# A change to a kernel

A Trainium2 kernel in Tile for eight cores. Each change is traced through the code before it is run; then its result is given, and at the end why.

## The inputs

From the reference program:

~~~python
kernel_name = 'mk_sandwich_d1_jaxref_r8_bdc7f3'
_drawn_inputs = setup_float32
def setup_float32(seed: int=0):
    np.random.seed(seed)
    _w = jnp.asarray
    def _L0_attn_setup():
        import jax, jax.numpy as jnp
        import numpy as np
        B, T, C = (64, 32, 128)
        N_HEAD, HEAD_SIZE, KV_RANK = (16, 64, 128)
        BLOCK_SIZE = 32
        key = jax.random.key(0)
        ks = jax.random.split(key, 5)
        HD = N_HEAD * HEAD_SIZE
        def init(k, shape):
            fan_in = shape[0]
            bound = 1.0 / np.sqrt(fan_in)
            return jax.random.uniform(k, shape, jnp.float32, -bound, bound)
        return {'x': jax.random.normal(ks[0], (B, T, C), jnp.float32), 'w_kv_down': init(ks[1], (C, KV_RANK)), 'w_kv_up': init(ks[2], (KV_RANK, 2 * HD)), 'w_q': init(ks[3], (C, HD)), 'w_out': init(ks[4], (HD, C))}
    _L0_attn_in = _L0_attn_setup()
    def _L0_ffn_setup():
        import jax, jax.numpy as jnp
        import numpy as np
        B, S, D, F, E = (1, 128, 128, 512, 8)
        EPS = 1e-05
        def _sublayer(xs, g, b, W1e, b1e, W2e, b2e):
            mu = jnp.mean(xs, axis=-1, keepdims=True)
            var = jnp.mean(jnp.square(xs - mu), axis=-1, keepdims=True)
            h = (xs - mu) * jax.lax.rsqrt(var + EPS) * g + b
            return xs + jax.nn.relu(h @ W1e.T + b1e) @ W2e.T + b2e
        key = jax.random.key(0)
        ks = jax.random.split(key, 4)
        x = jax.random.normal(ks[0], (B, S, D), jnp.float32)
        centroids = jax.random.normal(ks[1], (E, D), jnp.float32) * 0.1
        gamma = jnp.ones((E, D), jnp.float32)
        beta = jnp.zeros((E, D), jnp.float32)
        W1 = jax.random.normal(ks[2], (E, F, D), jnp.float32) * 0.02
        b1 = jnp.zeros((E, F), jnp.float32)
        W2 = jax.random.normal(ks[3], (E, D, F), jnp.float32) * 0.02
        b2 = jnp.zeros((E, D), jnp.float32)
        return {'x': x, 'centroids': centroids, 'gamma': gamma, 'beta': beta, 'W1': W1, 'b1': b1, 'W2': W2, 'b2': b2}
    _L0_ffn_in = _L0_ffn_setup()
    _d = {'L0_attn_x': _L0_attn_in['x'], 'L0_attn_w_kv_down': _L0_attn_in['w_kv_down'], 'L0_attn_w_kv_up': _L0_attn_in['w_kv_up'], 'L0_attn_w_q': _L0_attn_in['w_q'], 'L0_attn_w_out': _L0_attn_in['w_out'], 'L0_ffn_centroids': _L0_ffn_in['centroids'], 'L0_ffn_gamma': _L0_ffn_in['gamma'], 'L0_ffn_beta': _L0_ffn_in['beta'], 'L0_ffn_W1': _L0_ffn_in['W1'], 'L0_ffn_b1': _L0_ffn_in['b1'], 'L0_ffn_W2': _L0_ffn_in['W2'], 'L0_ffn_b2': _L0_ffn_in['b2']}
    _x0 = _d['L0_attn_x']
    _d['L0_attn_x'] = jax.random.normal(jax.random.fold_in(jax.random.key(0), 1), (32, 256, 128), dtype=_x0.dtype)
    del _x0
    return _d
def setup_float32(seed=0):
    import zlib
    import numpy as np
    out = dict(_drawn_inputs(seed))
    spreads = {'L0_ffn_gamma': (1.0, 0.6),
     'L0_ffn_beta': (0.0, 2.0),
     'L0_ffn_b1': (0.0, 0.755),
     'L0_ffn_b2': (0.0, 0.1)}
    factors = {}
    for name, (base, spread) in spreads.items():
        noise = np.random.default_rng([zlib.crc32(name.encode()), seed]).standard_normal(out[name].shape)
        drawn = base * np.exp(spread * noise) if base else spread * noise
        out[name] = jnp.asarray(drawn.astype(out[name].dtype))
    for name, factor in factors.items():
        out[name] = (out[name] * factor).astype(out[name].dtype)
    return out
def setup_inputs():
    return {k: jnp.asarray(v).astype(jnp.bfloat16) for k, v in setup_float32(0).items()}
~~~

## The kernel

This version passes the check below.

~~~python
import contextlib
import concourse.bass as bass
import concourse.tile as tile
from concourse import mybir
from concourse.kernels.custom_comms.mesh import tile_mesh_allgather_device
F32 = mybir.dt.float32
BF = mybir.dt.bfloat16
ALU = mybir.AluOpType
ACT = mybir.ActivationFunctionType
AX = mybir.AxisListType
EPS = 1e-5
NT = 8
NB = 4
NH = 16
E = 8
N_PA, N_PY = 6, 1
class Buf:
    def __init__(self, cls):
        self.cls, self.users, self.end, self.slot, self.tile = cls, 0, 0.0, None, None
class Op:
    def __init__(self, fn, opts, deps, prio, allocs, uses, tail):
        self.fn, self.opts, self.deps, self.prio = fn, opts, deps, prio
        self.allocs, self.uses, self.tail = allocs, uses, tail
        self.end = self.eng = None
        self.share = 1.0
class Planner:
    def __init__(self, slots):
        self.ops, self.slots = [], slots
    def op(self, fn, opts, deps=(), prio=0.0, allocs=(), uses=(), tail=0.0):
        o = Op(fn, opts, [d for d in deps if d is not None], prio, list(allocs), list(uses), tail)
        for u in o.uses + o.allocs:
            u.users += 1
        self.ops.append(o)
        return o
    @staticmethod
    def lat(src, dst):
        if src == dst:
            return 0.0 if src in ("pe", "x") else 130.0
        return {"pe": 200.0, "x": 0.0, "sp": 0.0}.get(src, 150.0)
    def run(self):
        free = {}
        pool = {c: [0.0] * len(v) for c, v in self.slots.items()}
        held = {c: [False] * len(v) for c, v in self.slots.items()}
        todo = list(self.ops)
        waiting = {id(o): sum(1 for d in o.deps) for o in todo}
        outs = {}
        for o in todo:
            for d in o.deps:
                outs.setdefault(id(d), []).append(o)
        ready = [o for o in todo if waiting[id(o)] == 0]
        left = len(todo)
        ticks = {}
        def cost(e, st, dur):
            return dur * 1.6 if e == "pe" and ticks.get((st + 1954.0) // 3413 - 1, 0.0) < 3060 else dur
        while left:
            cands = []
            for o in ready:
                slot_t = 0.0
                need = {}
                for b in o.allocs:
                    need[b.cls] = need.get(b.cls, 0) + 1
                for c, n in need.items():
                    avail = sorted(t for t, h in zip(pool[c], held[c]) if not h)
                    if len(avail) < n:
                        slot_t = None
                        break
                    slot_t = max(slot_t, avail[n - 1] + 150.0)
                if slot_t is None:
                    continue
                best = None
                for e, dur in o.opts:
                    st = max(free.get(e, 0.0), slot_t)
                    for d in o.deps:
                        st = max(st, d.end + self.lat(d.eng, e))
                    dur = cost(e, st, dur)
                    if best is None or st + dur < best[0] + best[2]:
                        best = (st, e, dur)
                cands.append((best, o))
            first = min(c[0][0] for c in cands)
            (st, e, dur), o = min((c for c in cands if c[0][0] <= first + 100.0), key=lambda c: (c[1].prio, c[0][0]))
            o.eng, o.end = e, st + dur + o.tail
            free[e] = st + dur
            if e == "pe":
                k = (st + 1954.0) // 3413
                ticks[k] = ticks.get(k, 0.0) + o.opts[0][1] / 0.52 * o.share
            for b in o.allocs:
                i = min((i for i in range(len(pool[b.cls])) if not held[b.cls][i]), key=lambda i: pool[b.cls][i])
                held[b.cls][i] = True
                b.slot = self.slots[b.cls][i]
                b.index = i
            o.fn(e)
            for b in o.uses + o.allocs:
                b.users -= 1
                b.end = max(b.end, o.end)
                if b.users == 0:
                    held[b.cls][b.index] = False
                    pool[b.cls][b.index] = b.end
            ready.remove(o)
            left -= 1
            for n in outs.get(id(o), ()):
                waiting[id(n)] -= 1
                if waiting[id(n)] == 0:
                    ready.append(n)
        return max(free.values())
def input_shard_spec():
    return {"L0_attn_x": (("core_a", "core_b", "hbm"), None, None)}
def kernel(tc, ins, outs):
    nc = tc.nc
    P = 128
    x_d = ins["L0_attn_x"]
    nc.scalar.preload_act_table_set("natural_log_exp_and_others")
    cp = tc.sbuf_pool(name="const", bufs=1)
    wk = tc.sbuf_pool(name="work", bufs=3)
    with cp as const, wk as work, tc.sbuf_pool(name="stat", bufs=3) as stat, tc.sbuf_pool(name="evp", bufs=2) as evp, tc.sbuf_pool(name="pp", bufs=6) as ppool, \
            contextlib.ExitStack() as stack:
        slots = {c: [stack.enter_context(pool(name="%s%d" % (c, i), bufs=1)) for i in range(n)]
                 for c, n, pool in (("pa", N_PA, tc.psum_pool), ("py", N_PY, tc.psum_pool), ("po", 1, tc.psum_pool),
                                    ("pp", 6, tc.sbuf_pool), ("hid", 4, tc.sbuf_pool), ("hm", 12, tc.sbuf_pool),
                                    ("yn", 2, tc.sbuf_pool), ("yT", 2, tc.sbuf_pool))}
        xb = const.tile([P, NT, P], BF, name="xb")
        xv = x_d[:, :, :].rearrange("b (p t) c -> p b (t c)", t=2)
        nc.sync.dma_start(out=xb[:, 0:2, :].rearrange("p t c -> p (t c)"), in_=xv[:, 0, :])
        wkd = const.tile([P, P], BF, name="wkd")
        nc.scalar.dma_start(out=wkd[:], in_=ins["L0_attn_w_kv_down"][:, :])
        wq = const.tile([P, 1024], BF, name="wq")
        nc.sync.dma_start(out=wq[:], in_=ins["L0_attn_w_q"][:, :])
        wkv = const.tile([P, 2048], BF, name="wkv")
        for i in range(2):
            nc.scalar.dma_start(out=wkv[:, i * 1024:(i + 1) * 1024], in_=ins["L0_attn_w_kv_up"][:, i * 1024:(i + 1) * 1024])
        nc.sync.dma_start(out=xb[:, 2:8, :].rearrange("p (b t) c -> p b (t c)", t=2), in_=xv[:, 1:4, :])
        won = const.tile([P, 8, P], BF, name="won")
        nc.sync.dma_start(out=won[:], in_=ins["L0_attn_w_out"][:, :].rearrange("(ch p) o -> p ch o", p=P))
        sm = const.tile([24, P], BF, name="sm")
        nc.sync.dma_start(out=sm[0:8, :], in_=ins["L0_ffn_gamma"][:, :])
        nc.sync.dma_start(out=sm[8:16, :], in_=ins["L0_ffn_beta"][:, :])
        cen = const.tile([E, P], BF, name="cen")
        nc.sync.dma_start(out=cen[:], in_=ins["L0_ffn_centroids"][:, :])
        b1n = const.tile([P, 512], BF, name="b1n")
        nc.gpsimd.memset(b1n[:], 0.0)
        nc.sync.dma_start(out=b1n[0:E, :], in_=ins["L0_ffn_b1"][:, :])
        b2n = const.tile([P, P], BF, name="b2n")
        nc.gpsimd.memset(b2n[:], 0.0)
        nc.sync.dma_start(out=b2n[0:E, :], in_=ins["L0_ffn_b2"][:, :])
        woT = const.tile([P, 1, 1024], BF, name="woT")
        for i in range(2):
            nc.sync.dma_start_transpose(out=woT[:, :, i * 512:(i + 1) * 512], in_=ins["L0_attn_w_out"][i * 512:(i + 1) * 512, :])
        W1T = const.tile([P, E, 512], BF, name="W1T")
        for e in range(E):
            nc.sync.dma_start_transpose(out=W1T[:, e:e + 1, :], in_=ins["L0_ffn_W1"][e, :, :])
        W2T = const.tile([P, E, 4, P], BF, name="W2T")
        for e in range(E):
            nc.sync.dma_start_transpose(out=W2T[:, e, :, :], in_=ins["L0_ffn_W2"][e, :, :])
        ones = const.tile([P, P], F32, name="ones")
        nc.gpsimd.memset(ones[:], 1.0)
        idb = const.tile([P, P], BF, name="idb")
        nc.gpsimd.affine_select(out=idb[:], in_=ones[:], pattern=[[-1, P]], compare_op=ALU.is_equal, fill=0.0, base=0, channel_multiplier=1)
        V = const.tile([P, NT, NH, 65], BF, name="V")
        nc.gpsimd.memset(V[:, :, :, 64:65], 1.0)
        eps_t = const.tile([P, 1], F32, name="eps_t")
        nc.gpsimd.memset(eps_t[:], EPS)
        pl = Planner(slots)
        op = pl.op
        def cols(*n):
            return sum(max(28.0, 0.52 * k) for k in n)
        def copy_to(e, out, in_):
            if e == "a":
                nc.scalar.copy(out, in_)
            else:
                nc.vector.tensor_copy(out, in_)
        def evac_opts(n, fast=False):
            return [("a", 58 + 0.833 * n), ("d", 68 + (0.52 if fast else 1.04) * n)]
        def at(t):
            return op(lambda e: None, [("x", 0.0)], prio=-1e9, tail=t)
        cn = [0]
        def sb(shape, dt=F32):
            cn[0] += 1
            return const.tile(shape, dt, name="t%d" % cn[0])
        def psum(buf, shape, dt=F32):
            buf.tile = buf.slot.tile(shape, dt, name="ps")
            return buf.tile
        d_x0, d_wkd, d_wq, d_wk, d_wv, d_x, d_won = [at(t) for t in (2300, 2600, 3400, 4300, 5000, 6200, 7700)]
        d_woT = at(10300)
        d_W1T = [at(11100 + 1154 * e) for e in range(E)]
        d_W2T = [at(20300 + 1154 * e) for e in range(E)]
        xnT = sb([P, 1024], BF)
        latT = sb([P, 1024], BF)
        QT = sb([P, 8, 1024], BF)
        KT = sb([P, 8, 1024], BF)
        yns, yTs = [Buf("yn") for b in range(NB)], [Buf("yT") for b in range(NB)]
        x1 = sb([P, NT, P])
        sc = sb([P, NT, E])
        rcs = sb([P, NB, 8, 4, 1])
        sx = sb([P, NT, E])
        wo = sb([P, 8, 136], BF)
        W1p = sb([P, E, 512], BF)
        hhs = [sb([P, 2, P], BF) for b in range(NB)]
        ohbs = [sb([P, 2, P], BF) for b in range(NB)]
        for b in range(NB):
            nc.gpsimd.memset(ohbs[b][:], 0.0)
            nc.gpsimd.memset(hhs[b][:, :, 0:1], 1.0)
        desc = sb([P, 1, E])
        for e in range(E):
            nc.gpsimd.memset(desc[:, :, e:e + 1], float(E - e))
        ev = sb([P, P], BF)
        nc.gpsimd.iota(ev[:], pattern=[[0, P]], base=0, channel_multiplier=1, allow_small_or_imprecise_dtypes=True)
        B = sb([P, P], BF)
        nc.gpsimd.tensor_copy(B[:], idb[:])
        nc.gpsimd.memset(B[0:1, :], -1.0)
        nc.gpsimd.memset(B[:, 0:1], 0.0)
        Z = sb([P, E, P], BF)
        nc.gpsimd.memset(Z[:], 0.0)
        nc.gpsimd.tensor_copy(Z[:, :, 0:1], idb[:, 0:E].rearrange("p (e o) -> p e o", o=1))
        d_c = at(2600)
        def stats(src, n, deps, prio, uses=()):
            st, mv = sb([P, n, 6]), sb([P, n, 2])
            def f(e):
                for t in range(n):
                    nc.vector.bn_stats(out=st[:, t, :], in_=src(t))
                for t in range(n):
                    nc.vector.bn_aggr(out=mv[:, t, :], in_=st[:, t, :])
            return mv, op(f, [("d", 280 * n + 60)], deps, prio, uses=uses)
        def rsqrt(out, in_, bias, deps, prio):
            def f(e):
                nc.scalar.activation(out, in_, ACT.Ln, bias=bias)
                nc.scalar.activation(out, out, ACT.Exp, scale=-0.5)
            return op(f, [("a", 430)], deps, prio)
        o_ln, o_q, o_k, o_v = {}, {}, {}, {}
        def ln1(b, prio):
            t0 = 2 * b
            sl = slice(b * 256, b * 256 + 256)
            mv, o = stats(lambda t: xb[:, t0 + t, :], 2, [d_x0 if b == 0 else d_x], prio)
            r, xn = sb([P, 2, 1]), sb([P, 2, P], BF)
            o = rsqrt(r[:], mv[:, :, 1:2], eps_t[:], [o, d_c], prio)
            def apply(e):
                for t in range(2):
                    nc.vector.tensor_scalar(xn[:, t, :], xb[:, t0 + t, :], mv[:, t, 0:1], r[:, t, :], op0=ALU.subtract, op1=ALU.mult)
            o = op(apply, [("d", 450)], [o], prio)
            pa = Buf("pa")
            def tr(e):
                pt = psum(pa, [P, 256], BF)
                for t in range(2):
                    nc.tensor.transpose(pt[:, t * P:(t + 1) * P], xn[:, t, :], idb[:])
            o = op(tr, [("pe", cols(128, 128))], [o], prio, allocs=[pa])
            ox = op(lambda e: copy_to(e, xnT[:, sl].rearrange("q (p t) -> q t p", t=2), pa.tile[:].rearrange("q (t p) -> q t p", t=2)), evac_opts(256), [o], prio, uses=[pa])
            pa2 = Buf("pa")
            o = op(lambda e: nc.tensor.matmul(psum(pa2, [P, 256])[:], wkd[:], xnT[:, sl], start=True, stop=True),
                   [("pe", cols(256))], [ox, d_wkd], prio, allocs=[pa2])
            ol = op(lambda e: copy_to(e, latT[:, sl], pa2.tile[:]), evac_opts(256), [o], prio, uses=[pa2])
            o_ln[b] = (ox, ol)
        def qkv(b, prio, step):
            sl = slice(b * 256, b * 256 + 256)
            ox, ol = o_ln[b]
            k = [0]
            def qk(dst, w, src, h2, deps, book):
                pa = Buf("pa")
                def mm(e):
                    pt = psum(pa, [P, 2, 256])
                    for i in range(2):
                        hp = h2 * 2 + i
                        nc.tensor.matmul(pt[:, i, :], w[:, hp * P:(hp + 1) * P], src[:, sl], start=True, stop=True)
                pr = prio + step * k[0]
                k[0] += 1
                o = op(mm, [("pe", cols(256, 256))], deps, pr, allocs=[pa])
                book[b, h2] = op(lambda e: copy_to(e, dst[:, h2 * 2:h2 * 2 + 2, sl], pa.tile[:]), evac_opts(512), [o], pr, uses=[pa])
            def vv(t, g):
                pa = Buf("pa")
                def mm(e):
                    nc.tensor.matmul(psum(pa, [P, 512])[:], latT[:, t * P:(t + 1) * P], wkv[:, 1024 + g * 512:1024 + (g + 1) * 512], start=True, stop=True)
                pr = prio + step * k[0]
                k[0] += 1
                o = op(mm, [("pe", cols(512))], [ol, d_wv], pr, allocs=[pa])
                o_v[t, g] = op(lambda e: copy_to(e, V[:, t, g * 8:(g + 1) * 8, 0:64], pa.tile[:].rearrange("p (h d) -> p h d", d=64)),
                               evac_opts(512), [o], pr, uses=[pa])
            for h2 in range(4):
                qk(QT, wq, xnT, h2, [ox, d_wq], o_q)
                qk(KT, wkv, latT, h2, [ol, d_wk], o_k)
                if h2 % 2 == 0:
                    for t in (2 * b, 2 * b + 1):
                        vv(t, h2 // 2)
        o_T = {}
        o_rc = []
        def attn(b, prio, step):
            q0, t0 = b * 256, 2 * b
            mults = {}
            def pair(hp):
                pr = prio + step * hp
                s = [Buf("pa"), Buf("pa")]
                pb, yb = Buf("pp"), Buf("py")
                def smm(e):
                    for h in range(2):
                        psum(s[h], [P, 384])
                    for lo, hi, k0 in ((0, 256, 0), (256, 384, 128)):
                        for h in range(2):
                            rows = slice(h * 64, h * 64 + 64)
                            nc.tensor.matmul(s[h].tile[:, lo:hi], KT[rows, hp, q0 + k0:q0 + k0 + 128], QT[rows, hp, q0 + k0:q0 + 256], start=True, stop=True)
                o = op(smm, [("pe", 420.0)], [o_q[b, hp // 2], o_k[b, hp // 2]], pr, allocs=s)
                o.share = 0.48
                def ex(h):
                    if h == 0:
                        pb.tile = pb.slot.tile([P, 2, 3, 128], BF, name="p")
                    nc.scalar.activation(pb.tile[:, h, :, :].rearrange("p a q -> p (a q)"), s[h].tile[:], ACT.Exp, scale=0.125)
                e0 = op(lambda e: ex(0), [("a", 372.0)], [o], pr, allocs=[pb], uses=[s[0]])
                e1 = op(lambda e: ex(1), [("a", 372.0)], [o, e0], pr, uses=[s[1], pb])
                def mask(e):
                    p = pb.tile
                    nc.gpsimd.affine_select(out=p[:, :, 0:3:2, :], in_=p[:, :, 0:3:2, :], pattern=[[0, 2], [0, 2], [1, 128]], compare_op=ALU.is_ge, fill=0.0, base=0, channel_multiplier=-1)
                m = op(mask, [("p", 580.0)], [e0, e1], pr, uses=[pb])
                def pv(e):
                    p = pb.tile
                    y = psum(yb, [P, 2, 2, 65])
                    for h in range(2):
                        hh = hp * 2 + h
                        nc.tensor.matmul(y[:, 0, h, :], p[:, h, 0, :], V[:, t0, hh, :], start=True, stop=True)
                        nc.tensor.matmul(y[:, 1, h, :], p[:, h, 1, :], V[:, t0, hh, :], start=True, stop=False)
                        nc.tensor.matmul(y[:, 1, h, :], p[:, h, 2, :], V[:, t0 + 1, hh, :], start=False, stop=True)
                o = op(pv, [("pe", 6 * 36.0)], [m, o_v[t0, hp // 4], o_v[t0 + 1, hp // 4]], pr, allocs=[yb], uses=[pb])
                rc = rcs[:, b, hp, :, :]
                r = op(lambda e: nc.vector.reciprocal(rc, yb.tile[:, :, :, 64:65].rearrange("p a h o -> p (a h) o")),
                       [("d", 90.0)], [o], pr, uses=[yb])
                o_rc.append(r)
                def mult(e):
                    if hp == 0:
                        yns[b].tile = yns[b].slot.tile([P, 2, 1024], BF, name="yn")
                    nc.vector.tensor_tensor(
                        yns[b].tile[:, :, hp * P:(hp + 1) * P].rearrange("p t (h d) -> p t h d", d=64), yb.tile[:, :, :, 0:64],
                        rc.rearrange("p (a h) o -> p a h o", a=2).to_broadcast([P, 2, 2, 64]), op=ALU.mult)
                mults[hp] = op(mult, [("d", 335.0)], [r] + ([mults[0]] if hp else []), pr, allocs=[yns[b]] if hp == 0 else [],
                               uses=[yb] + ([yns[b]] if hp else []))
                if hp % 4 == 3:
                    for t in range(2):
                        def tr(e, t=t):
                            if hp == 3 and t == 0:
                                yTs[b].tile = yTs[b].slot.tile([P, 8, 2 * P], BF, name="yT")
                            nc.sync.dma_start_transpose(out=yTs[b].tile[:, hp - 3:hp + 1, t * P:(t + 1) * P], in_=yns[b].tile[:, t, (hp - 3) * P:(hp + 1) * P])
                        first = hp == 3 and t == 0
                        o_T[t0 + t, hp // 4] = op(tr, [("sp", 1154.0)], [mults[k] for k in range(hp - 3, hp + 1)] + ([] if first else [o_T[t0, 0]]), pr, tail=1900.0,
                                                  allocs=[yTs[b]] if first else [], uses=[yns[b]] + ([] if first else [yTs[b]]))
            for hp in range(8):
                pair(hp)
        o_set = {}
        def setup_routing(prio):
            mu, cc, chl = sb([E, 1]), sb([E, P]), sb([E, 2, P], BF)
            o = op(lambda e: nc.vector.tensor_reduce(mu[:], cen[:], axis=AX.X, op=ALU.add), [("d", 200.0)], [d_won], prio)
            o = op(lambda e: nc.vector.tensor_scalar(mu[:], mu[:], 1.0 / 128, None, op0=ALU.mult), [("d", 66.0)], [o], prio)
            o = op(lambda e: nc.vector.tensor_scalar(cc[:], cen[:], mu[:], None, op0=ALU.subtract), [("d", 200.0)], [o], prio)
            o = op(lambda e: nc.vector.tensor_copy(chl[:, 0, :], cc[:]), [("d", 130.0)], [o], prio)
            o = op(lambda e: nc.vector.tensor_sub(chl[:, 1, :], cc[:], chl[:, 0, :]), [("d", 200.0)], [o], prio)
            pa, cT = Buf("pa"), sb([P, 2, E], BF)
            def tr(e):
                pt = psum(pa, [P, 2, E], BF)
                for i in range(2):
                    nc.tensor.transpose(pt[:, i, :], chl[:, i, :], idb[0:E, 0:E])
            o = op(tr, [("pe", 250.0)], [o, d_c], prio, allocs=[pa])
            oc = op(lambda e: nc.vector.tensor_copy(cT[:], pa.tile[:]), [("d", 75.0)], [o], prio, uses=[pa])
            xT = sb([P, NT, P], BF)
            pa1, pa2, pa3 = Buf("pa"), Buf("pa"), Buf("pa")
            def trx(e):
                pt = psum(pa1, [P, NT, P], BF)
                for t in range(NT):
                    nc.tensor.transpose(pt[:, t, :], xb[:, t, :], idb[:])
            o = op(trx, [("pe", 500.0)], [d_x, d_c], prio, allocs=[pa1])
            o = op(lambda e: copy_to(e, xT[:], pa1.tile[:]), evac_opts(1024, True), [o], prio, uses=[pa1])
            def dots(e):
                px = psum(pa2, [P, NT, E])
                for t in range(NT):
                    for i in range(2):
                        nc.tensor.matmul(px[:, t, :], xT[:, t, :], cT[:, i, :], start=(i == 0), stop=(i == 1))
            o = op(dots, [("pe", 16 * 28.0)], [o, oc], prio, allocs=[pa2])
            o_set["sx"] = op(lambda e: nc.vector.tensor_copy(sx[:], pa2.tile[:]), [("d", 130.0)], [o], prio, uses=[pa2])
            wm = sb([P, 8, 1])
            o = op(lambda e: nc.vector.tensor_reduce(wm[:], won[:], axis=AX.X, op=ALU.add), [("d", 1130.0)], [d_won], prio)
            o = op(lambda e: nc.vector.tensor_scalar(wm[:], wm[:], 1.0 / 128, None, op0=ALU.mult), [("d", 70.0)], [o], prio)
            o1 = op(lambda e: nc.gpsimd.tensor_tensor(wo[:, :, 0:P], won[:], wm[:].to_broadcast([P, 8, P]), op=ALU.subtract), [("p", 1850.0)], [o], prio + 4)
            def wc(e):
                pw = psum(pa3, [P, 8, E])
                for ch in range(8):
                    for i in range(2):
                        nc.tensor.matmul(pw[:, ch, :], woT[:, 0, ch * P:(ch + 1) * P], cT[:, i, :], start=(i == 0), stop=(i == 1))
            o = op(wc, [("pe", 16 * 28.0)], [oc, d_woT], prio, allocs=[pa3])
            o2 = op(lambda e: nc.vector.tensor_copy(wo[:, :, P:136], pa3.tile[:]), [("d", 130.0)], [o], prio, uses=[pa3])
            o_set["wo"] = (o1, o2)
        def fold(prio, step):
            smT, G = sb([P, 16]), sb([P, E, P], BF)
            pa = Buf("pa")
            o = op(lambda e: nc.tensor.transpose(psum(pa, [P, 16], BF)[:], sm[0:16, :], idb[0:16, 0:16]), [("pe", 150.0)], [d_won, d_c], prio, allocs=[pa])
            o = op(lambda e: nc.vector.tensor_copy(smT[:], pa.tile[:]), [("d", 80.0)], [o], prio, uses=[pa])
            o = op(lambda e: nc.vector.tensor_tensor(G[:], B[:].rearrange("p (o d) -> p o d", o=1).to_broadcast([P, E, P]), smT[:, 0:E].rearrange("p (e o) -> p e o", o=1).to_broadcast([P, E, P]), op=ALU.mult), [("d", 1130.0)], [o], prio)
            og = op(lambda e: nc.vector.tensor_copy(G[:, :, 0:1], smT[:, 8:16].rearrange("p (e o) -> p e o", o=1)), [("d", 75.0)], [o], prio)
            def one(e_):
                pw = Buf("pa")
                def mm(e):
                    pt = psum(pw, [P, 512])
                    nc.tensor.matmul(pt[:], G[:, e_, :], W1T[:, e_, :], start=True, stop=False)
                    nc.tensor.matmul(pt[:], Z[:, e_, :], b1n[:], start=False, stop=True)
                o = op(mm, [("pe", cols(512, 512))], [og, d_W1T[e_]], prio + step * e_, allocs=[pw])
                o_set["w1", e_] = op(lambda e: copy_to(e, W1p[:, e_, :], pw.tile[:]), evac_opts(512), [o], prio + step * e_, uses=[pw])
            for e_ in range(E):
                one(e_)
        state = {}
        def chain(b, prio):
            t0 = 2 * b
            ts = slice(t0, t0 + 2)
            pa = Buf("pa")
            def proj(t):
                if t == 0:
                    psum(pa, [P, 2, 136])
                for ch in range(8):
                    nc.tensor.matmul(pa.tile[:, t, :], yTs[b].tile[:, ch, t:2 * P:2], wo[:, ch, :], start=(ch == 0), stop=(ch == 7))
            o1 = op(lambda e: proj(0), [("pe", 8 * 72.0)], [o_T[t0, 0], o_T[t0, 1], o_T[t0 + 1, 0], o_T[t0 + 1, 1], *o_set["wo"]], prio, allocs=[pa], uses=[yTs[b]])
            o2 = op(lambda e: proj(1), [("pe", 8 * 72.0)], [o1], prio, uses=[pa, yTs[b]])
            mv, o = stats(lambda t: pa.tile[:, t, 0:P], 2, [o1, o2], prio, uses=[pa])
            r = sb([P, 2, 1])
            o = rsqrt(r[:], mv[:, :, 1:2], eps_t[:], [o], prio)
            def res1(e):
                for t in range(2):
                    nc.vector.scalar_tensor_tensor(x1[:, t0 + t, :], in0=pa.tile[:, t, 0:P], scalar=r[:, t, :], in1=xb[:, t0 + t, :], op0=ALU.mult, op1=ALU.add)
            def score(e):
                for t in range(2):
                    nc.vector.scalar_tensor_tensor(sc[:, t0 + t, :], in0=pa.tile[:, t, P:136], scalar=r[:, t, :], in1=sx[:, t0 + t, :], op0=ALU.mult, op1=ALU.add)
            ox = op(res1, [("d", 520.0)], [o], prio, uses=[pa])
            osc = op(score, [("d", 280.0)], [o, o_set["sx"]], prio + 0.5, uses=[pa])
            mv, o = stats(lambda t: x1[:, t0 + t, :], 2, [ox], prio)
            a, rr = sb([P, 2, 2]), sb([P, 2, 2])
            def av(e):
                nc.vector.tensor_scalar(a[:, :, 0:1], mv[:, :, 1:2], EPS, None, op0=ALU.add)
                nc.vector.tensor_scalar(a[:, :, 1:2], mv[:, :, 1:2], 1.0 + EPS, EPS * EPS, op0=ALU.mult, op1=ALU.add)
            oa = op(av, [("d", 140.0)], [o], prio)
            orr = rsqrt(rr[:], a[:], 0.0, [oa], prio)
            mx, m2, oh = sb([P, 2, 1]), sb([P, 2, 1]), sb([P, 2, E])
            ohb, hh = ohbs[b], hhs[b]
            omx = op(lambda e: nc.vector.tensor_reduce(mx[:], sc[:, ts, :], axis=AX.X, op=ALU.max), [("d", 90.0)], [osc], prio + 0.5)
            o = op(lambda e: nc.vector.tensor_tensor(oh[:], sc[:, ts, :], mx[:].to_broadcast([P, 2, E]), op=ALU.is_equal), [("d", 90.0)], [omx], prio)
            o = op(lambda e: nc.vector.tensor_tensor(oh[:], oh[:], desc[:].to_broadcast([P, 2, E]), op=ALU.mult), [("d", 90.0)], [o], prio)
            o = op(lambda e: nc.vector.tensor_reduce(m2[:], oh[:], axis=AX.X, op=ALU.max), [("d", 90.0)], [o], prio)
            o = op(lambda e: nc.vector.tensor_tensor(ohb[:, :, 0:E], oh[:], m2[:].to_broadcast([P, 2, E]), op=ALU.is_equal), [("d", 90.0)], [o], prio)
            p1, ohT = Buf("pa"), sb([P, 256], BF)
            def tr(buf, src):
                pt = psum(buf, [P, 256], BF)
                for t in range(2):
                    nc.tensor.transpose(pt[:, t * P:(t + 1) * P], src[:, t, :], idb[:])
            o = op(lambda e: tr(p1, ohb), [("pe", cols(128, 128))], [o], prio, allocs=[p1])
            oT = op(lambda e: copy_to(e, ohT[:], p1.tile[:]), evac_opts(256, True), [o], prio, uses=[p1])
            p2, eb = Buf("pa"), sb([P, 256], BF)
            o = op(lambda e: nc.tensor.matmul(psum(p2, [P, 256])[:], ev[:], ohT[:], start=True, stop=True), [("pe", cols(256))], [oT], prio, allocs=[p2])
            oeb = op(lambda e: copy_to(e, eb[:], p2.tile[:]), evac_opts(256), [o], prio, uses=[p2])
            def hhat(e):
                for t in range(2):
                    nc.vector.tensor_scalar(hh[:, t, 1:P], x1[:, t0 + t, 1:P], mv[:, t, 0:1], rr[:, t, 1:2], op0=ALU.subtract, op1=ALU.mult)
            o = op(hhat, [("d", 520.0)], [orr], prio)
            p3, hhT = Buf("pa"), sb([P, 256], BF)
            o = op(lambda e: tr(p3, hh), [("pe", cols(128, 128))], [o], prio, allocs=[p3])
            ohh = op(lambda e: copy_to(e, hhT[:], p3.tile[:]), evac_opts(256, True), [o], prio, uses=[p3])
            ar = sb([P, 2, 1])
            o = op(lambda e: nc.vector.tensor_mul(mx[:], mx[:], rr[:, :, 0:1]), [("d", 70.0)], [orr, omx], prio + 5)
            o = op(lambda e: nc.scalar.activation(ar[:], mx[:], ACT.Exp, scale=-1.0), [("a", 100.0)], [o], prio + 5)
            o = op(lambda e: nc.vector.scalar_tensor_tensor(ar[:], in0=ar[:], scalar=1.0, in1=rr[:, :, 0:1], op0=ALU.add, op1=ALU.mult), [("d", 80.0)], [o], prio + 5)
            oar = op(lambda e: nc.vector.reciprocal(ar[:], ar[:]), [("d", 80.0)], [o], prio + 5)
            hm = [Buf("hm") for e_ in range(E)]
            ohm = []
            def eq(e_):
                hm[e_].tile = hm[e_].slot.tile([P, 256], BF, name="hm")
                nc.vector.tensor_scalar(hm[e_].tile[:], eb[:], float(e_), None, op0=ALU.is_equal)
            for e_ in range(E):
                o = op(lambda e, e_=e_: eq(e_), [("d", 136.0)], [oeb], prio + 1 + e_ * 0.1, allocs=[hm[e_]])
                ohm.append(op(lambda e, e_=e_: (nc.vector if e == "d" else nc.gpsimd).tensor_tensor(hm[e_].tile[:], hm[e_].tile[:], hhT[:], op=ALU.mult),
                              [("d", 205.0), ("p", 630.0)] if e_ < 2 or b == NB - 1 else [("p", 630.0)], [o, ohh], prio + 1 + e_ * 0.1, uses=[hm[e_]]))
            state[b] = (a, ar, oar, ohT, oT, hm, ohm, ox)
        res = {}
        def moe(b, prio, step):
            a, ar, oar, ohT, oT, hm, ohm, ox = state[b]
            t0 = 2 * b
            po = Buf("po")
            last = op(lambda e: nc.tensor.matmul(psum(po, [P, 256])[:], b2n[:], ohT[:], start=True, stop=False), [("pe", cols(256))], [oT, d_won], prio, allocs=[po])
            def expert(e_, last):
                hid = Buf("hid")
                rel = []
                def half(f2):
                    pr = prio + step * (2 * e_ + f2)
                    ph = Buf("pa")
                    def mm(e):
                        pt = psum(ph, [P, 2, 256])
                        for i in range(2):
                            fc = f2 * 2 + i
                            nc.tensor.matmul(pt[:, i, :], W1p[:, e_, fc * P:(fc + 1) * P], hm[e_].tile[:], start=True, stop=True)
                    o = op(mm, [("pe", cols(256, 256))], [ohm[e_], o_set["w1", e_]], pr, allocs=[ph], uses=[hm[e_]])
                    def relu(e):
                        if f2 == 0:
                            hid.tile = hid.slot.tile([P, 4, 256], BF, name="h")
                        dst = hid.tile[:, f2 * 2:f2 * 2 + 2, :]
                        if e == "a":
                            nc.scalar.activation(dst, ph.tile[:], ACT.Relu)
                        else:
                            nc.vector.tensor_scalar(dst, ph.tile[:], 0.0, None, op0=ALU.max)
                    rel.append(op(relu, evac_opts(512), [o] + rel, pr, allocs=[hid] if f2 == 0 else [], uses=[ph] + ([hid] if f2 else [])))
                half(0)
                half(1)
                def second(e):
                    for fc in range(4):
                        nc.tensor.matmul(po.tile[:], W2T[:, e_, fc, :], hid.tile[:, fc, :], start=False, stop=(e_ == E - 1 and fc == 3))
                return op(second, [("pe", cols(256, 256, 256, 256))], rel + [last, d_W2T[e_]], prio + step * (2 * e_ + 1), uses=[hid, po])
            for e_ in range(E):
                last = expert(e_, last)
            fin = -500.0
            yo, pt = sb([P, 256], BF), Buf("pa")
            o = op(lambda e: copy_to(e, yo[:], po.tile[:]), evac_opts(256), [last], fin, uses=[po])
            def tr(e):
                psum(pt, [P, 2, P], BF)
                for t in range(2):
                    nc.tensor.transpose(pt.tile[:, t, :], yo[:, t * P:(t + 1) * P], idb[:])
            o = op(tr, [("pe", cols(128, 128))], [o], fin, allocs=[pt])
            fo = sb([P, 2, P])
            def comb(e):
                for t in range(2):
                    nc.vector.scalar_tensor_tensor(fo[:, t, :], in0=pt.tile[:, t, :], scalar=ar[:, t, :], in1=x1[:, t0 + t, :], op0=ALU.mult, op1=ALU.add)
            o = op(comb, [("d", 520.0)], [o, oar, ox], fin, uses=[pt])
            m5, o = stats(lambda t: fo[:, t, :], 2, [o], fin)
            v5 = sb([P, 2, 1])
            o = op(lambda e: nc.vector.scalar_tensor_tensor(v5[:], in0=a[:, :, 0:1], scalar=EPS, in1=m5[:, :, 1:2], op0=ALU.mult, op1=ALU.add), [("d", 80.0)], [o], fin)
            o = rsqrt(v5[:], v5[:], 0.0, [o], fin)
            res[b] = const.tile([P, 2, P], BF, name="res%d" % b)
            def norm(t):
                nc.vector.tensor_scalar(fo[:, t, :], fo[:, t, :], m5[:, t, 0:1], v5[:, t, :], op0=ALU.subtract, op1=ALU.mult)
            def add(e, t):
                (nc.vector if e == "d" else nc.gpsimd).tensor_tensor(res[b][:, t, :], fo[:, t, :], x1[:, t0 + t, :], op=ALU.add)
            for t in range(2):
                q = op(lambda e, t=t: norm(t), [("d", 260.0)], [o], fin)
                op(lambda e, t=t: add(e, t), [("p", 340.0), ("d", 200.0)], [q], fin)
        def send(b):
            every = evp.tile([P, 8, 256], BF, name="every")
            nc.gpsimd.tensor_copy(every[0:1, 0, 0:1], yTs[3].tile[0:1, 7, 255:256])
            tile_mesh_allgather_device(tc, every[:], res[b][:].rearrange("p t c -> p (t c)"), "R p f -> S p R f", replica_groups=[list(range(8))])
            ov = outs[0][:, :, :].rearrange("(r b) (p t) c -> p r b (t c)", r=8, t=2)
            nc.sync.dma_start(out=ov[:, :, b, :], in_=every[:])
        W, MOE_LAG = 14.0, 18.0
        for b in range(NB):
            ln1(b, -100.0 + b if b == 0 else -20.0 + 3 * b)
        setup_routing(3.0)
        fold(20.0, 1.0)
        for b in range(NB):
            qkv(b, -50.0 if b == 0 else (b - 1) * W + 3.0, 1.0)
        for b in range(NB):
            attn(b, b * W, W / 8)
            chain(b, -300.0)
            moe(b, (b + 1) * W + MOE_LAG, W / 16)
        with tc.manual_schedule(engines={mybir.EngineType.PE, mybir.EngineType.Activation, mybir.EngineType.DVE, mybir.EngineType.Pool, mybir.EngineType.SP}):
            pl.run()
        for b in range(NB):
            send(b)
~~~

## The check

Each version is built for the chip and then run in the instruction-level simulator with its race detector on. The run must end, and the outputs must be finite and agree with the reference within bounds. A version can fail by a data race, a semaphore race, a deadlock, NaN or inf, wrong values, a read of memory that it has not written, or a refusal by the build. The simulator fills memory that was never written with NaN and refuses most reads of bytes that still belong to an earlier tile. Tile gives a tile its slot at its first write; tiles of one tag take their slots in the order in which the code first writes them, while other ready work may be reordered; a deadlock over slots is found when the kernel is built.

## Change 1, to the kernel above

~~~diff
--- before.py
+++ after.py
@@ -77,7 +77,7 @@
                         best = (st, e, dur)
                 cands.append((best, o))
             first = min(c[0][0] for c in cands)
-            (st, e, dur), o = min((c for c in cands if c[0][0] <= first + 100.0), key=lambda c: (c[1].prio, c[0][0]))
+            (st, e, dur), o = min((c for c in cands if c[0][0] <= first + 60.0), key=lambda c: (c[1].prio, c[0][0]))
             o.eng, o.end = e, st + dur + o.tail
             free[e] = st + dur
             if e == "pe":
@@ -210,6 +210,8 @@
         Z = sb([P, E, P], BF)
         nc.gpsimd.memset(Z[:], 0.0)
         nc.gpsimd.tensor_copy(Z[:, :, 0:1], idb[:, 0:E].rearrange("p (e o) -> p e o", o=1))
+        onb = sb([P, 1], BF)
+        nc.gpsimd.memset(onb[:], 1.0)
         d_c = at(2600)
         def stats(src, n, deps, prio, uses=()):
             st, mv = sb([P, n, 6]), sb([P, n, 2])
@@ -517,7 +519,8 @@
             v5 = sb([P, 2, 1])
             o = op(lambda e: nc.vector.scalar_tensor_tensor(v5[:], in0=a[:, :, 0:1], scalar=EPS, in1=m5[:, :, 1:2], op0=ALU.mult, op1=ALU.add), [("d", 80.0)], [o], fin)
             o = rsqrt(v5[:], v5[:], 0.0, [o], fin)
-            res[b] = const.tile([P, 2, P], BF, name="res%d" % b)
+            if b not in res:
+                res[b] = const.tile([P, 2, P], BF, name="res%d" % b)
             def norm(t):
                 nc.vector.tensor_scalar(fo[:, t, :], fo[:, t, :], m5[:, t, 0:1], v5[:, t, :], op0=ALU.subtract, op1=ALU.mult)
             def add(e, t):
@@ -531,18 +534,97 @@
             tile_mesh_allgather_device(tc, every[:], res[b][:].rearrange("p t c -> p (t c)"), "R p f -> S p R f", replica_groups=[list(range(8))])
             ov = outs[0][:, :, :].rearrange("(r b) (p t) c -> p r b (t c)", r=8, t=2)
             nc.sync.dma_start(out=ov[:, :, b, :], in_=every[:])
-        W, MOE_LAG = 14.0, 18.0
+        okf = sb([P, 4])
+        nc.gpsimd.memset(okf[:], 0.0)
+        def check():
+            t1 = sb([P, NB * 32])
+            rc = rcs[:].rearrange("p b h a o -> p (b h a o)")
+            def f(e):
+                nc.vector.tensor_scalar(t1[:], rc, 2.0 ** -60, None, op0=ALU.is_ge)
+                nc.vector.scalar_tensor_tensor(t1[:], in0=rc, scalar=2.0 ** 60, in1=t1[:], op0=ALU.is_le, op1=ALU.mult)
+                nc.vector.tensor_reduce(okf[:, 0:1], t1[:], axis=AX.X, op=ALU.min)
+            op(f, [("d", 700.0)], list(o_rc), -250.0)
+        def unsafe_count():
+            okall = const.tile([P, 8, 4], F32, name="okall")
+            nc.gpsimd.tensor_copy(okall[0:1, 0, 0:1], yTs[3].tile[0:1, 7, 255:256])
+            tile_mesh_allgather_device(tc, okall[:].rearrange("p r f -> p r f"), okf[:], "R p f -> S p R f", replica_groups=[list(range(8))])
+            m = const.tile([P, 1], BF, name="okm")
+            nc.vector.tensor_reduce(m[:], okall[:, :, 0:1].rearrange("p r f -> p (r f)"), axis=AX.X, op=ALU.min)
+            pc = slots["pa"][0].tile([1, 1], F32, name="ps")
+            nc.tensor.matmul(pc[:], m[:], onb[:], start=True, stop=True)
+            cnt = const.tile([1, 1], mybir.dt.int32, name="cnt")
+            nc.vector.tensor_copy(cnt[:], pc[:])
+            _, vals = nc.values_load_multi_w_load_instructions(cnt[0:1, 0:1], min_val=0, max_val=128,
+                                                               skip_runtime_bounds_check_because="a count of at most 128 ones")
+            return vals[0]
+        def attn_safe(b):
+            t0 = 2 * b
+            yT = yTs[b].tile = yTs[b].slot.tile([P, 8, 2 * P], BF, name="yT")
+            yn = yns[b].tile = yns[b].slot.tile([P, 2, 1024], BF, name="yn")
+            for t in range(2):
+                q = slice((t0 + t) * P, (t0 + t + 1) * P)
+                nk = (t + 1) * P
+                for h in range(NH):
+                    rows = slice(h % 2 * 64, h % 2 * 64 + 64)
+                    ps = slots["pa"][h % 2].tile([P, 256], F32, name="ps")
+                    nc.tensor.matmul(ps[:, 0:nk], QT[rows, h // 2, q], KT[rows, h // 2, t0 * P:t0 * P + nk], start=True, stop=True)
+                    s = work.tile([P, 256], F32, name="s_safe")
+                    nc.vector.tensor_copy(s[:, 0:nk], ps[:, 0:nk])
+                    nc.gpsimd.affine_select(out=s[:, nk - P:nk], in_=s[:, nk - P:nk], pattern=[[-1, P]], compare_op=ALU.is_ge, fill=-3.0e38, base=0, channel_multiplier=1)
+                    m = stat.tile([P, 1], F32, name="m_safe")
+                    nc.vector.tensor_reduce(m[:], s[:, 0:nk], axis=AX.X, op=ALU.max)
+                    nc.vector.tensor_scalar(s[:, 0:nk], s[:, 0:nk], m[:], None, op0=ALU.subtract)
+                    p = work.tile([P, 256], BF, name="p_safe")
+                    nc.scalar.activation(p[:, 0:nk], s[:, 0:nk], ACT.Exp, scale=0.125)
+                    pt = slots["pa"][2 + h % 2].tile([P, 256], BF, name="ps")
+                    for k in range(t + 1):
+                        nc.tensor.transpose(pt[:, k * P:(k + 1) * P], p[:, k * P:(k + 1) * P], idb[:])
+                    pT = work.tile([P, 256], BF, name="pT_safe")
+                    nc.vector.tensor_copy(pT[:, 0:nk], pt[:, 0:nk])
+                    y = slots["py"][0].tile([P, 65], F32, name="ps")
+                    for k in range(t + 1):
+                        nc.tensor.matmul(y[:], pT[:, k * P:(k + 1) * P], V[:, t0 + k, h, :], start=(k == 0), stop=(k == t))
+                    r = stat.tile([P, 1], F32, name="r_safe")
+                    nc.vector.reciprocal(r[:], y[:, 64:65])
+                    nc.vector.tensor_scalar(yn[:, t, h * 64:(h + 1) * 64], y[:, 0:64], r[:], None, op0=ALU.mult)
+                for g in range(2):
+                    pt = slots["pa"][4 + g].tile([P, 4, P], BF, name="ps")
+                    for k in range(4):
+                        nc.tensor.transpose(pt[:, k, :], yn[:, t, (g * 4 + k) * P:(g * 4 + k + 1) * P], idb[:])
+                    nc.vector.tensor_copy(yT[:, g * 4:g * 4 + 4, t * P:(t + 1) * P], pt[:])
+        W, MOE_LAG = 15.0, 20.0
         for b in range(NB):
             ln1(b, -100.0 + b if b == 0 else -20.0 + 3 * b)
         setup_routing(3.0)
-        fold(20.0, 1.0)
+        fold(8.0, 1.5)
         for b in range(NB):
-            qkv(b, -50.0 if b == 0 else (b - 1) * W + 3.0, 1.0)
+            qkv(b, -50.0 if b == 0 else (b - 1) * W + 1.0, 1.0)
         for b in range(NB):
             attn(b, b * W, W / 8)
             chain(b, -300.0)
             moe(b, (b + 1) * W + MOE_LAG, W / 16)
+        check()
         with tc.manual_schedule(engines={mybir.EngineType.PE, mybir.EngineType.Activation, mybir.EngineType.DVE, mybir.EngineType.Pool, mybir.EngineType.SP}):
             pl.run()
         for b in range(NB):
             send(b)
+        good = unsafe_count()
+        with tc.If(good < 129):
+            pl = Planner(slots)
+            op = pl.op
+            for k in list(o_set):
+                o_set[k] = (at(0), at(0)) if k == "wo" else at(0)
+            d_c, d_won = at(0), at(0)
+            d_W2T = [at(0) for e in range(E)]
+            for b in range(NB):
+                yns[b], yTs[b] = Buf("yn"), Buf("yT")
+                bufs = [Buf("pa") for i in range(N_PA)] + [Buf("py"), yns[b], yTs[b]]
+                o = op(lambda e, b=b: attn_safe(b), [("x", 1000.0)], [], 1000.0 * b, allocs=bufs)
+                for t in range(2):
+                    for g in range(2):
+                        o_T[2 * b + t, g] = o
+                chain(b, 1000.0 * b + 1)
+                moe(b, 1000.0 * b + 2, 1.0)
+            pl.run()
+            for b in range(NB):
+                send(b)
~~~

### Trace

1. Hunks in order.
   - Planner pick window 100.0 to 60.0: emission order of every `Op`.
   - `onb` [P,1] BF, memset 1.0 on Pool.
   - `if b not in res`: a second `moe(b)` reuses `res[b]`.
   - `okf` [P,4] F32; `check()` writes `okf[:, 0:1]` from `rcs`.
   - `unsafe_count()`: `okall` [P,8,4], a ninth allgather, a min, a 1x1 matmul in `pa` slot 0, an int32 count loaded to registers.
   - `attn_safe(b)`: `pa` slots 0 to 5, `py` slot 0, new tags in `work` and `stat`, `yn` and `yT`.
   - `W`, `MOE_LAG`, `fold`, `qkv` priorities; `check()` call.
   - After the sends: `tc.If(good < 129)` holding a second Planner with `attn_safe`, `chain`, `moe`, `send`.

2. Window and priorities. Does a new order allow a read before its write? Each op is emitted only when `waiting[id(o)] == 0`, and `held` guards a slot until `b.users == 0`. Order can move, but data producers are named in `deps` (for instance `comb` has `[o, oar, ox]`). What remains is an empty `cands`, which would raise in `min`. In `moe`, priorities still rise with `b` and with `2 * e_ + f2`, so an older batch wins a tie for `hid`, `po`. No cycle is visible, though the greedy run is not simulated in full.

3. `check()`. `rcs` is [P,4,8,4,1]; the rearranged view has 128 columns, `t1` is [P, NB*32] = [P,128]. All 32 reciprocals are in `o_rc`, passed as deps. `is_ge`, `is_le` times `t1`, then min: 0 or 1 in `okf[:, 0:1]`. Columns 1 to 3 come from the memset, so the gather reads only written bytes.

4. `unsafe_count()`. `okall[0:1, 0, 0:1]` takes a converted copy of `yTs[3].tile`, written by then; the gather fills all of [P,8,4], matching `every`'s form with f=4. The reduce reads 8 columns. Is a BF `m` harmful? The op is `min` over 0 and 1: no accumulation, exact in BF. Matmul `m` [128,1] by `onb` [128,1] gives [1,1] in PSUM, both BF; VectorE copies it to int32 in SBUF, legal for a PSUM read. The count is 0 to 128.

5. The branch. With a maximum of 128, `good < 129` is true on every core. The fallback therefore always runs, on all eight cores alike, so no core is missing from the gathers inside. The final output is the fallback's. Its correctness decides.

6. Rebinding. `op`, `d_won`, `d_W2T` are names of `kernel`, and `chain`, `moe`, `at` read them when called, so they get new Ops. `o_set` and `yTs` are changed in place. `"wo"` receives a pair, which `*o_set["wo"]` needs. `o_T` names one Op four times; `waiting` counts four and `outs` holds four entries, so it falls to 0 once.

7. Are the persistent inputs still intact? `QT`, `KT`, `V`, `xb`, `sx`, `wo`, `W1p`, `W2T` lie in `const` under their own names and nothing in `chain` or `moe` writes them. `hhs[:, :, 0:1]` = 1.0 and the zero columns of `ohbs` survive, since `hhat` writes 1:P and the one-hot writes 0:E. `x1`, `sc` and `res[b]` are rewritten in full.

8. `attn_safe`, first trip b=0, t=0, h=0: `nk`=128; Q[64,128] by K[64,128] gives queries by keys in `pa`0. The mask keeps q-k >= 0 on columns 0:128. Max, subtract, Exp with 0.125, transpose into `pa`2 (BF out for BF in), one matmul with `V[:, 0, 0, :]`, whose column 64 is 1.0. `y[:, 64:65]` is at least about 1, so the reciprocal is finite; the filled -3.0e38 gives 0.
   Middle trip b=1, t=1, h=5: rows 64:128, index 2, queries 384:512, keys 256:512, mask on 128:256, the second key tile; k=0,1 accumulate with start then stop. Columns 0:256 of `s`, `p`, `pT` are all written.
   Last, b=3, t=1, h=15: queries 896:1024, `V` tiles 6 and 7, `yn` columns 960:1024.

9. Token order. `ln1` stores `q (p t)` so `xnT` columns are natural tokens, 2p+t. `attn_safe` writes `yT[:, ch, t*P:(t+1)*P]` for natural query tile t, 4 channels per g. `proj` reads `t:2 * P:2`, the even or odd tokens, which match `xb`'s t. The layouts agree, and both halves are written before `chain`.

10. PSUM. Banks: 6+1+1 = 8, every new tile at most 1 KiB. Row tiles: even h uses rows 0:64 into `pa`0, odd h rows 64:128 into `pa`1. The PSUM page of the Trainium skill says different row tiles must not write one bank together; here they have separate banks, and reuse as a new tile waits for release. GpSimd's `affine_select` works on the SBUF copy `s`, not on PSUM. Each VectorE instruction has one PSUM tensor at most.

11. Slots in the second run. `attn_safe` takes all six `pa`, `py`, one `yn`, one `yT`; the indices 0 to 5 used literally are therefore all its own. `yn` has one user and frees at once; `yT` frees after `proj(1)`. Could b=1 starve? It waits until all six `pa` are free, which costs time only, since b=0 holds a `pa` only to its evacuation. Could moe(1) hold all four `hid` while moe(0) still needs one, with `po` held? moe(0)'s halves have priorities about 1000 lower and their `hm` are made earlier, so they take `pa` and `hid` first. Emission order is itself a valid order for the one-buffer pools, so later reordering in first-write order closes no cycle.

12. SBUF, per partition. Constant tiles before about 131,680; slot pools 9216+8192+6144+8192+8192 = 39,936; `evp` 8192: 179,808. Added: 768 for flags and count, `work` 3*2048 = 6144, `stat` 192, second chains 4*1984 = 7936, second moe 4*1664 = 6656. Total 201,504 against about 208 KiB. About 11 KiB is left, so it fits unless the gather allocates much per call; its body is not printed.

13. Second `send`. Its `every` takes a copy of the fallback's `yTs[3].tile[0:1,7,255:256]`, written by g=1, t=1. `res[b]` is rewritten after the first gather read it, and `outs[0]` is written twice with the same region; Tile tracks both accesses. Whether the gather's cross-core signals behave inside an `If` is decided in lines left out; uniform taking of the branch favours it.

14. Weighing. No certain fault was found. The riskiest new access is `proj` reading `yT` made by `attn_safe`; the write `yT[:, g * 4:g * 4 + 4, t * P:(t + 1) * P]` covers it in the right order. Left over are builder questions: a gather inside the branch, an always-true bound, a BF min. The forecast is a pass, with the fallback giving the final, correct values.

Verdict before the run: it passes the check (chance of passing: 70 in 100).

### Result

The version passed the check.

## Why change 1 passed

A near version read memory that it had not written, or went out of bounds:

~~~text
concourse.bass_interp.WorkerFailure: Worker process crashed during simulation: 1 (exit code 1), 3 (exit code 1), 5 (exit code 1), 6 (exit code 1), 7 (exit code 1), 8 (exit code 1)
Worker 1 raised RuntimeError: Attempt to read data for sbuf tensor t24_310 (id: 45) accessed memory that's partially uninitialized
(The other workers' errors are in this exception's `raised`, and on stderr.)
~~~

From that version to this one:

~~~diff
--- before.py
+++ after.py
@@ -536,4 +536,5 @@
             nc.sync.dma_start(out=ov[:, :, b, :], in_=every[:])
         okf = sb([P, 4])
+        nc.gpsimd.memset(okf[:], 0.0)
         def check():
             t1 = sb([P, NB * 32])
@@ -609,5 +610,5 @@
             send(b)
         good = unsafe_count()
-        with tc.If(good < 128):
+        with tc.If(good < 129):
             pl = Planner(slots)
             op = pl.op
~~~

The decisive place is the gather of the flag. `check()` writes only `okf[:, 0:1]`, while `unsafe_count()` sends `okf[:]`, all four columns of [P,4]. `nc.gpsimd.memset(okf[:], 0.0)` supplies columns 1 to 3.

The near version lacked that line and stopped with `sbuf tensor t24_310` "partially uninitialized". Counting `sb` calls in program order makes `onb` number 23 and `okf` number 24, so the message fits `okf`: one column written, four read. The rule is the checker's own: most reads of bytes never written are refused, this gather's read of `okf` among them.

The other differing line, `good < 129`, does not bear on that failure. The count is a sum of 128 flags of 0 or 1, so the branch is always taken and the checked output comes from the fallback.

There the likeliest break was token order: `attn_safe` writes natural query tiles at `t * P:(t + 1) * P`, and `proj` reads `t:2 * P:2`, which picks tokens 2p+t, the order of `xb`. Slots hold because the op that runs `attn_safe` allocates all six `pa`, the `py`, a `yn` and a `yT` before those literal indices are used. PSUM stays within eight banks.

On a chip. No chip run of this version is shown, and a pass in the simulator leaves that open.

The trace in hindsight. The forecast was right. Step 3 decided it: it named the single written column, the memset and the gather's full read; without the memset that read fits the near version's message. Steps 6 to 11 closed the fallback that step 5 found to run always.

Step 1 calls the flag's gather a ninth allgather; in code order it is the fifth of nine. The space sum of step 12 recounts: 179,808 plus 768, 6144, 192, 7936 and 6656 gives 201,504.

Steps 12 and 13 rested on left-out lines, the body of `tile_mesh_allgather_device`. The pass settles for the build and simulator that its allocations fit and that four gathers inside a branch taken on every core are accepted; a branch taken on only some cores is not run. Step 2 did not simulate the greedy order; the pass shows that it ends.

To carry over. When a new small tile is written in one column but sent whole by a collective, check who writes the remaining columns. When a branch bound lies above the largest possible count, trace the branch body as the code that makes the output.
